# A change to a kernel

A Trainium2 kernel in raw Bass. Each change is traced through the code before it is run; then its result is given, and at the end why.

## The inputs

From the reference program:

~~~python
kernel_name = 'mk_gnn_resnorm_d1_gnn_r8_35aaa1'
_drawn_inputs = setup_inputs
def setup_inputs(seed: int=0):
    np.random.seed(seed)
    _w = jnp.asarray
    def _rec_inputs():
        import jax
        import jax.numpy as jnp
        _gk = jax.random.key(seed)
        x = -0.0005121 + 1.001 * jax.random.normal(jax.random.fold_in(_gk, 1), (6250, 64), jnp.float32)
        src = jax.random.randint(jax.random.fold_in(_gk, 2), (200000,), 0, 6250, jnp.int32)
        dst = jax.random.randint(jax.random.fold_in(_gk, 3), (200000,), 0, 6250, jnp.int32)
        _o = jnp.argsort(dst, stable=True)
        src = src[_o]
        dst = dst[_o]
        edge_attr_64 = -9.77346e-05 + 0.999888 * jax.random.normal(jax.random.fold_in(_gk, 12), (200000, 64), jnp.float32)
        return (x, src, dst, edge_attr_64)
    x, src, dst, edge_attr_64 = _rec_inputs()
    def _L0_gnn_setup():
        import jax, jax.numpy as jnp
        import numpy as np
        N_NODES = 6250
        N_EDGES = 100000
        D_EDGE = 64
        D_NODE = 64
        D_IN = 2 * D_EDGE + D_NODE
        D_HID = 256
        D_OUT = 64
        key = jax.random.key(seed)
        ks = jax.random.split(key, 6)
        node_feat = jax.random.normal(ks[0], (N_NODES, D_NODE), dtype=jnp.float32)
        edge_feat = jax.random.normal(ks[1], (N_EDGES, D_EDGE), dtype=jnp.float32)
        senders = jax.random.randint(ks[2], (N_EDGES,), 0, N_NODES, dtype=jnp.int32)
        receivers = jax.random.randint(ks[3], (N_EDGES,), 0, N_NODES, dtype=jnp.int32)
        W1 = jax.random.normal(ks[4], (D_IN, D_HID), dtype=jnp.float32) * (1.0 / np.sqrt(D_IN))
        b1 = jnp.zeros((D_HID,), dtype=jnp.float32)
        W2 = jax.random.normal(ks[5], (D_HID, D_OUT), dtype=jnp.float32) * (1.0 / np.sqrt(D_HID))
        b2 = jnp.zeros((D_OUT,), dtype=jnp.float32)
        return {'node_feat': node_feat, 'edge_feat': edge_feat, 'senders': senders, 'receivers': receivers, 'W1': W1, 'b1': b1, 'W2': W2, 'b2': b2}
    _L0_gnn_all = _L0_gnn_setup()
    _L0_gnn_in = {k: v for k, v in _L0_gnn_all.items() if k in ('W1', 'b1', 'W2', 'b2')}
    del _L0_gnn_all
    return {'x': x, 'src': src, 'dst': dst, 'edge_attr_64': edge_attr_64, 'L0_gnn_W1': _L0_gnn_in['W1'], 'L0_gnn_b1': _L0_gnn_in['b1'], 'L0_gnn_W2': _L0_gnn_in['W2'], 'L0_gnn_b2': _L0_gnn_in['b2']}
def setup_inputs(seed=0):
    import zlib
    import numpy as np
    out = dict(_drawn_inputs(seed))
    spreads = {'L0_gnn_b1': (0.0, 0.355), 'L0_gnn_b2': (0.0, 0.281)}
    factors = {}
    for name, (base, spread) in spreads.items():
        noise = np.random.default_rng([zlib.crc32(name.encode()), seed]).standard_normal(out[name].shape)
        drawn = base * np.exp(spread * noise) if base else spread * noise
        out[name] = jnp.asarray(drawn.astype(out[name].dtype))
    for name, factor in factors.items():
        out[name] = (out[name] * factor).astype(out[name].dtype)
    return out
~~~

## The kernel

This version passes the check below. Parts that the changes do not touch are left out, as marked.

~~~python
from contextlib import ExitStack
import concourse.bass as bass
from concourse import mybir
from concourse.alu_op_type import AluOpType as ALU
N_NODES = 6250
N_EDGES = 200000
D = 64
D_HID = 256
P = 128
EPS = 1e-05
COLS = 16
QUAD = 4
QUADS = COLS // QUAD
CHUNK = P * COLS
N_CHUNKS = -(-N_EDGES // CHUNK)
LAST_EDGES = N_EDGES - (N_CHUNKS - 1) * CHUNK
HALVES = 2
HALF = COLS // HALVES
WINDOW = P // HALVES
# ... lines 20 to 36 left out
MINI = 4
# ... lines 38 to 41 left out
SLOT_GROUPS = -(-N_NODES // GROUP_NODES)
NODE_PAIRS = SLOT_GROUPS // 2
# ... lines 44 to 50 left out
UNIT_FROM = [TILES * u // UNITS // 2 * 2 for u in range(UNITS + 1)]
# ... lines 52 to 64 left out
BATCH_TILES = BATCH_CHUNKS * MINIS
# ... lines 66 to 72 left out
def build(nc, x, src, dst, edges, w1, b1, w2, b2, consts, out):
# ... lines 74 to 78 left out
    AX = mybir.AxisListType
# ... lines 80 to 83 left out
    with ExitStack() as ctx:
        def sb(name, shape, dt=fp32):
            return ctx.enter_context(nc.sbuf_tensor(name, shape, dt))
        def ps(name, shape):
            return ctx.enter_context(nc.psum_tensor(name, shape, fp32))
        def sem(name):
            return ctx.enter_context(nc.semaphore(name))
        cst = sb("cst", [P, 3 * P + 4 + SLOT_COLS + NODE_PAIRS + SLOT_GROUPS])
        ident = cst[:, 0:P]
        iota = cst[:, P:2 * P]
# ... lines 94 to 98 left out
        pair_first = cst[:, 3 * P + 3 + SLOT_COLS:3 * P + 3 + SLOT_COLS + NODE_PAIRS]
        group_slot = cst[:, 3 * P + 3 + SLOT_COLS + NODE_PAIRS:3 * P + 3 + SLOT_COLS + NODE_PAIRS + SLOT_GROUPS]
        minus_limit = cst[:, 3 * P + 3 + SLOT_COLS + NODE_PAIRS + SLOT_GROUPS:]
        iota_h = sb("iota_h", [P, SLOT_COLS], fp16)
        above_bf = sb("above_bf", [P, P], bf16)
        nothing = sb("nothing", [P, 6 * D], bf16)
# ... lines 105 to 114 left out
        cols_code = [sb(f"cols_code{n}", [P, N_CHUNKS, COLS], i16) for n in range(2)]
        cols_f = [sb(f"cols_f{n}", [P, N_CHUNKS, COLS]) for n in range(2)]
        lowest = sb("lowest", [N_CHUNKS, HALVES])
        highest = sb("highest", [N_CHUNKS, HALVES])
        wide = sb("wide", [N_CHUNKS, HALVES])
        diag = sb("diag", [N_CHUNKS, HALVES, N_CHUNKS])
        base = sb("base", [P, HALVES, N_CHUNKS])
        rel = sb("rel", [P, N_CHUNKS, COLS], bf16)
        win_at = sb("win_at", [1, 1 + N_CHUNKS, HALVES], i32)
        shift = sb("shift", [P, 1])
        flag_i = sb("flag_i", [P, 1], i32)
# ... lines 126 to 137 stand in the diff
        w1xo = sb("w1xo", [P, D_HID])
        fold_mat = sb("fold_mat", [P, D])
        w2s = sb("w2s", [P, 2, 2 * D])
# ... lines 141 to 148 left out
        with ExitStack() as early:
# ... lines 150 to 152 left out
            share_f = sb_early("share_f", [P, MINI, TILES])
            node_i = sb_early("node_i", [P, MINI, TILES], i32)
            slot_row = sb_early("slot_row", [1, SLOT_GROUPS, BATCH_TILES], bf16)
            from_group = sb_early("from_group", [P, MINI, SLOT_GROUPS + 1, BATCH_TILES], bf16)
            in_group = sb_early("in_group", [P, MINI, SLOT_GROUPS, BATCH_TILES], bf16)
            before = sb_early("before", [P, MINI, SLOT_GROUPS, BATCH_TILES], bf16)
            with ExitStack() as first:
                rows_i = [first.enter_context(nc.sbuf_tensor("rows_i0", [N_CHUNKS, CHUNK], i32)), rows_i1]
                rows_f = [first.enter_context(nc.sbuf_tensor(f"rows_f{n}", [N_CHUNKS, CHUNK], fp32)) for n in range(2)]
            place_flat = sb_early("place", [P, MINI, RANKS], fp16)
# ... lines 163 to 168 left out
        with ExitStack() as middle:
            def sb_middle(name, shape, dt=fp32):
                return middle.enter_context(nc.sbuf_tensor(name, shape, dt))
            with ExitStack() as sharing:
                to_slot = [sharing.enter_context(nc.sbuf_tensor(f"to_slot{m}", [P, MINI, SLOT_COLS], bf16)) for m in range(MINIS)]
                slots_out = [sharing.enter_context(nc.sbuf_tensor(f"slots_out{b}", [P, NODE_PAIRS, MINIS, SLOT_W], bf16))
# ... lines 175 to 189 left out
            sb_middle("end_sharing", [P, MINIS * MINI * SLOT_COLS // 2 + NODE_PAIRS * MINIS * SLOT_W - used])
            slots_in = [sb_middle(f"slots_in{r}", [P, PART_TILES, SLOT_W], bf16) for r in range(RING)]
            xs = sb_middle("xs", [P, N_TILES, D])
        sb("room", [P, CHUNK + 2 * MINI * TILES + (3 * MINI * RANKS + MINI * BATCH_TILES + RANKS) // 2
                    + max(3 * CHUNK, (MINI + 1) * RANKS // 2)])
        psum = ps("psum", [P, 8, 512])
# ... lines 196 to 203 stand in the diff
        s_cst = sem("s_cst")
        s_row = [sem(f"s_row{n}") for n in range(2)]
        s_w = sem("s_w")
# ... lines 207 to 222 left out
        s_rest = sem("s_rest")
        s_mid = sem("s_mid")
        s_lo = sem("s_lo")
        s_nodes = sem("s_nodes")
        s_same = sem("s_same")
        s_hot = sem("s_hot")
# ... lines 229 to 236 stand in the diff
        s_tab = [sem(f"s_tab{k}") for k in range(OUT_TABLES)]
        s_in = sem("s_in")
        s_inl = sem("s_inl")
# ... lines 240 to 255 left out
        s_folded = sem("s_folded")
# ... lines 257 to 267 left out
        s_o = sem("s_o")
        s_y = sem("s_y")
# ... lines 270 to 324 left out
        ROUNDS = -(-NODE_PAIRS // 2)
# ... lines 326 to 329 left out
        def unit_tiles(g, u, q):
            lead = 0 if (g, u) == (0, 0) else LEAD // 2 if (g, u) == LAST_UNIT else LEAD
            first = UNIT_FROM[u] + lead * q
# ... lines 333 to 363 left out
        def _(e):
# ... lines 365 to 372 left out
            def load_chunk(d, b, pads=1):
                at, parts_of = d * CHUNK, (P, P)
# ... lines 375 to 377 left out
                for h, n in enumerate(parts_of):
                    e.dma_start(feat[b][0:n, h * HALF:(h + 1) * HALF, :],
                                edges[bass.ds(at + h * HALF_EDGES, n * HALF), :].rearrange(
                                    "(p j) d -> p j d", j=HALF)).then_inc(s_feat[b], 16)
# ... lines 382 to 389 left out
            def step(c, i, b, mode, at):
                if not (isinstance(c, int) and c + 2 >= N_CHUNKS):
                    e.wait_ge(s_rest, c + 3)
                    load_chunk(c + 2, b)
                if mode.share:
                    e.wait_ge(s_slot_ev, CHUNK_ROUNDS * (at + 1) + BANKS)
# ... lines 396 to 421 left out
            with e.If(again > 0):
                def load_again(i, d, b):
                    e.wait_ge(s_rest, 2 * i + b + 1)
# ... lines 425 to 433 left out
                with e.Fori(0, N_TILES) as i:
                    e.wait_ge(s_ina, i + 1)
                    e.dma_start(in_now[:, :], in_tab[bass.ds(i * P, P), :]).then_inc(s_inl, 16)
# ... lines 437 to 450 left out
        def _(e):
# ... lines 452 to 455 left out
            def clear(table, s):
                e.dma_start(table.rearrange("(p t r) d -> p t (r d)", p=P, t=ZERO_TIMES),
                            zeros[:, :, :].to_broadcast([P, ZERO_TIMES, zeros.shape[2]])).then_inc(s, 16)
            for k in range(OUT_TABLES):
                clear(out_tab[k * TABLE_ROWS:(k + 1) * TABLE_ROWS, :], s_tab[k])
            e.memset(aggT[:, :], 0.0).then_inc(s_wadd, 1)
            def add_chunk(c, i, b, mode, at):
                e.wait_ge(s_tgt, c + 1)
                for t in range(mode.cols):
                    if t % QUAD == 0:
                        e.wait_ge(s_ev, quad_no(c, mode) + t // QUAD + 3)
                    at = bass.IndirectOffsetOnAxis(ap=target[b][:, t:t + 1], axis=0)
                    if mode.window:
# ... lines 469 to 471 left out
                        e.indirect_dma_start(out_tab, at, payload[b][:, t, :], None,
                                             element_offset=k * TABLE_ROWS * D, compute_op=ALU.add).then_inc(s_tab[k], 16)
                    else:
                        e.wait_ge(s_in, 16 * (COLS * (c - N_CHUNKS) + t + 1))
                        e.nop(nofuse=True)
                        e.indirect_dma_start(in_tab if mode is BY_DST else out_tab, at, payload[b][:, t, :], None,
                                             compute_op=ALU.add).then_inc(s_in, 16)
# ... lines 479 to 491 left out
            with e.If(again > 0):
# ... lines 493 to 497 left out
                e.wait_ge(s_in, 16 * (COLS * (N_CHUNKS + SHARE_CHUNKS) + 1))
                e.sem_inc(s_ina, 1)
            e.sem_inc(s_agg, 1)
            def group(j, g, b):
# ... lines 502 to 506 left out
                if isinstance(g, int) and g == GROUPS:
                    e.dma_start(out[NT * P:N_NODES, :], xs[0:REST, NT, :]).then_inc(s_out, 16)
# ... lines 509 to 513 left out
        def _(e):
# ... lines 515 to 536 left out
            e.dma_start(b2s[:, :], b2.rearrange("(a n) -> a n", a=1).to_broadcast([P, D])).then_inc(s_w, 16)
            def split_hi(i, c, b):
                e.wait_ge(s_feat[b], 32 * (i + 1))
                e.wait_ge(s_quad, QUADS * c + 1)
                e.activation(parts[b][:, :, 1:1 + D], feat[b][:, :, :], ACT.Copy).then_inc(s_hi, 1)
# ... lines 542 to 545 left out
            def split_mid(c, b):
                e.wait_ge(s_rest, c + 3)
                e.activation(parts[b][:, :, 1 + D:1 + 2 * D], rest[:, :, :], ACT.Copy).then_inc(s_mid, 1)
            def slots(i, s, b, rounds):
                for r in rounds:
# ... lines 551 to 554 left out
                    n = min(2, NODE_PAIRS - g)
# ... lines 556 to 558 left out
            def chunk(c, i, b, mode, at, ahead=True):
                ahead = ahead and not is_final(c)
                before = group_before(mode, at)
                if ahead and not mode.share:
                    split_hi(i + b, c + 1, 1 - b)
                if before is not None:
                    flush(before)
                for q in range(QUADS):
                    if q < len(mode.quads):
# ... lines 568 to 571 left out
                        quad = ps_pay[:, 0:n * (D + 1)].rearrange("p (t d) -> p t d", d=D + 1)
                        e.activation(payload[b][:, t:t + n, :], quad[:, :, 1:D + 1], ACT.Copy)
                        e.activation(again_sign[b][:, t:t + n], quad[:, :, 0], ACT.Sign, bias=minus_limit,
                                     scale=unweight).then_inc(s_ev, 1)
                    if mode.sums:
                        tiles_to_nodes(*at, q)
                    if before is not None and q in (1, 2):
                        put_sums(before, q - 1)
                    if ahead and not mode.share and q == 0:
                        split_mid(c + 1, 1 - b)
                    if mode.share:
                        if q == 0:
                            split_hi(i + b, c + 1, 1 - b)
                            put_nodes(at + 1, 1 - b)
                        slots(i, at, b, range(MINIS * q, MINIS * q + MINIS))
# ... lines 587 to 602 left out
            def tiles_to_nodes(g, u, q):
# ... lines 604 to 607 left out
                hi = min(tile_no(g, tiles[-1] + 1) + LEAD, NODE_PAIRS * TILES)
                mine = [divmod(n, TILES) for n in range(lo, hi) if by_scalar(n % TILES)]
                for k in range(0, len(mine), APARTS):
                    for at in mine[k:k + APARTS]:
# ... lines 612 to 620 left out
            def put_sums(g, h):
                e.wait_ge(s_fold, 2 * g + (h + 2))
                e.activation(aggT[D:2 * D, bass.ds(g * PAIR_NODES + GROUP_NODES * h, GROUP_NODES)], ps_fold,
                             ACT.Copy).then_inc(s_folded, 1)
# ... lines 625 to 655 left out
            def out_of_transposes(g, b):
                n = tiles_in(g) * P
                e.wait_ge(s_nt, g + 1)
                e.activation(xT[b][:, 0:n], bank[b][:, 0:n], ACT.Copy).then_inc(s_cat, 1)
            def group(j, g, b):
                n = tiles_in(g) * P
                e.wait_ge(s_o, g + 1)
                for m in range(2):
                    e.wait_ge(s_h, 2 * g + m + 1)
                    e.activation(hid[b][:, m, 0:n], bank[4 + m][:, 0:n], ACT.Relu,
# ... lines 666 to 672 left out
        def _(e):
# ... lines 674 to 676 left out
                ins.then_inc(s_pre, 1)
                e.wait_ge(s_pre, steps[0])
            e.memset(zeros[:, :, :], 0.0).then_inc(s_zero, 1)
# ... lines 680 to 689 stand in the diff
            def code_rows(n):
                return e.tensor_scalar(rows_code[n][:, :].rearrange("c (h j p) -> c h p j", h=HALVES, p=P),
                                       rows_i[n][:, :].rearrange("c (h p j) -> c h p j", h=HALVES, p=P), CODE, None, ALU.add)
            e.wait_ge(s_row[0], 64)
# ... lines 694 to 700 stand in the diff
            e.memset(ones_bf[:, :], 1.0)
            e.memset(slot[:, SHARE_CHUNKS, :], -1.0)
            e.memset(share_nodes[:, SHARE_CHUNKS, :, :], 0.0)
            e.memset(nothing[:, :], 0.0)
            e.tensor_copy(slot_row[:, :, :], group_slot[0:1, :].rearrange("p (g a) -> p g a", a=1).to_broadcast(
                [1, SLOT_GROUPS, BATCH_TILES])).then_inc(s_one, 1)
            for b in range(2):
                e.tensor_copy(parts[b][:, :, 0], weight.to_broadcast([P, COLS])).then_inc(s_one, 1)
            e.tensor_scalar(spare_row[:, :], part_no, float(SPARE), None, ALU.add).then_inc(s_one, 1)
            e.wait_ge(s_row[1], 64)
            halves = rows_i[1][:, :].rearrange("c (h k) -> c h k", h=HALVES)
            step(e.tensor_reduce(lowest[:, :], halves, AX.X, ALU.min))
            step(e.tensor_reduce(highest[:, :], halves, AX.X, ALU.max))
            step(e.tensor_tensor(wide[:, :], highest[:, :], lowest[:, :], ALU.subtract))
            step(e.tensor_scalar(wide[:, :], wide[:, :], WINDOW - 0.5, None, ALU.is_gt))
            for h in range(HALVES):
                last = e.tensor_scalar(diag[:, h, :], ident[0:N_CHUNKS, 0:N_CHUNKS], lowest[:, h:h + 1], None, ALU.mult)
            step(last)
            e.wait_ge(s_b, 1)
            lows = HALVES * N_CHUNKS
            step(e.tensor_copy(base[:, :, :].rearrange("p h c -> p (h c)"), bank[7][:, 0:lows]))
            step(e.tensor_copy(win_at[:, 1:, :].rearrange("p c h -> p h c"),
                               bank[7][0:1, 0:lows].rearrange("p (h c) -> p h c", h=HALVES)))
            step(e.tensor_reduce(is_wide[:, :], bank[7][:, lows:lows + HALVES], AX.X, ALU.max))
# ... lines 725 to 728 left out
            step(e.tensor_scalar(cols_code[0][:, :, :], cols_f[0][:, :, :], float(CODE), None, ALU.add))
# ... lines 730 to 737 left out
            def ranks():
# ... lines 739 to 742 left out
                for n in range(BATCHES_OF_RANKS):
# ... lines 744 to 764 left out
                    step(e.tensor_tensor(place[:, :, :, :].rearrange("p k g t -> p k (g t)"),
                                         before[:, :, :, :].rearrange("p k g t -> p k (g t)"),
                                         first_slot[:, :, :].rearrange("p (a g) t -> p a (g t)", a=1).to_broadcast(
                                             [P, MINI, RANKS]), ALU.add))
                    step(e.tensor_tensor(place[:, :, :, :], place[:, :, :, :], in_group[:, :, :, :], ALU.mult))
                    step(e.tensor_tensor(half_sum, place[:, :, 0:7, :], place[:, :, 7:14, :], ALU.add))
                    step(e.tensor_tensor(quarter_sum, half_sum[:, :, 0:3, :], half_sum[:, :, 3:6, :], ALU.add))
                    e.tensor_tensor(eighth_sum[:, :, 0, :], quarter_sum[:, :, 0, :], quarter_sum[:, :, 1, :], ALU.add)
                    step(e.tensor_tensor(eighth_sum[:, :, 1, :], quarter_sum[:, :, 2, :], half_sum[:, :, 6, :], ALU.add))
                    by_chunk = slot[:, BATCH_CHUNKS * n:BATCH_CHUNKS * (n + 1), :].rearrange("p c (m k) -> p k c m", m=MINIS)
                    eighths = [eighth_sum[:, :, h, :].rearrange("p k (c m) -> p k c m", m=MINIS) for h in range(2)]
                    for k in range(MINI):
                        last = e.tensor_tensor(by_chunk[:, k, :, :], eighths[0][:, k, :, :], eighths[1][:, k, :, :], ALU.add)
                    step(last)
                    e.wait_ge(s_totals, n + 1)
                    step(e.tensor_reduce(fullest[:, n:n + 1], all_ranks, AX.X, ALU.max))
                step(e.tensor_reduce(fullest[:, BATCHES_OF_RANKS:], fullest[:, 0:BATCHES_OF_RANKS], AX.X, ALU.max))
# ... lines 782 to 787 left out
            def split_rest(c, b):
# ... lines 789 to 791 left out
                e.tensor_tensor(rest[:, :, :], feat[b][:, :, :], parts[b][:, :, 1:1 + D],
                                ALU.subtract).then_inc(s_rest, 1)
            def split_lo(c, b):
# ... lines 795 to 813 stand in the diff
                    if k == 0:
                        e.wait_ge(s_slot, CHUNK_ROUNDS * s + ROUNDS * (m + 1))
                        e.nop(nofuse=True)
                    last = e.tensor_scalar(to_slot[m][:, k, :], iota_h[:, :],
                                           slot[:, bass.ds(s, 1), MINI * m + k:MINI * m + k + 1].rearrange("p a k -> p (a k)"),
                                           None, ALU.is_equal)
                if MINI - 1 in columns:
                    last.then_inc(s_to_slot, 1)
            def relative(g, p):
                e.wait_ge(s_slot_in[p % RING], g * (16 * (PARTS // RING)) + 16 * (p // RING + 1))
                e.nop(nofuse=True)
                n = PART_FROM[p + 1] - PART_FROM[p]
                e.scalar_tensor_tensor(slot_rel[p % RING][:, 0:n], slots_in[p % RING][:, 0:n, 3 * D],
                                       pair_first[:, bass.ds(g, 1)], slots_in[p % RING][:, 0:n, 3 * D + 1],
                                       ALU.subtract, ALU.add).then_inc(s_slot_rel, 1)
            def tiles_to_nodes(g, tiles):
                for i in tiles:
# ... lines 831 to 834 left out
                    if i == PART_FROM[p]:
                        if p + 1 < PARTS:
                            relative(g, p + 1)
                        elif g + 1 < NODE_PAIRS:
# ... lines 839 to 841 left out
                        continue
                    e.wait_ge(s_tile, tile_no(g, i) + 1)
# ... lines 844 to 853 stand in the diff
                n = mode.cols
                first = mode.only
                ins = e.scalar_tensor_tensor(target[b][:, first:n], again_sign[b][:, first:n], spare_row[:, 0:1],
                                             cols_f[mode.n][:, bass.ds(d, 1), first:n].rearrange("p a j -> p (a j)"),
                                             ALU.mult, ALU.max)
                if first:
                    ins = e.tensor_copy(target[b][:, 0:first], spare_row[:, 0:1].to_broadcast([P, first]))
                ins.then_inc(s_tgt, 1)
            def pad(c):
                e.wait_ge(s_rest, c + 1)
                e.memset(feat[1][:, HALF:COLS, :], 0.0).then_inc(s_pad, 1)
            def same_nodes(c, b, d, mode, q):
                t, n = mode.quads[q]
                e.wait_ge(s_nodes, quad_no(c, mode) + q + 1)
                own = cols_code[mode.n][:, bass.ds(d, 1), t:t + n].bitcast(bf16).rearrange(
                    "p a (j k) -> p (a j) k", k=1).to_broadcast([P, n, P])
                e.tensor_tensor(same[quad_buf(q, b, mode)][:, 0:n, :],
                                ps_nodes[:, 0:n * P].rearrange("p (j k) -> p j k", k=P),
                                own, ALU.is_equal).then_inc(s_same, 1)
            def summing_chunk(c, i, b, mode, g, u):
# ... lines 874 to 889 stand in the diff
                            split_lo(c + 1, 1 - b)
                        late = 2 * LEAD if ahead else LEAD
# ... lines 892 to 894 left out
                    else:
                        tiles_to_nodes(g, tiles)
# ... lines 897 to 914 stand in the diff
                to_slots(s + 1, 0, (1, 2, 3))
            def chunk(c, i, b, mode, at, d=None, ahead=True):
                if mode.share:
                    sharing_chunk(c, i, b, mode, at)
                    return
                d = c if d is None else d
                if mode.sums:
# ... lines 922 to 939 stand in the diff
            def prologue(c):
                split_rest(c, 0)
# ... lines 942 to 944 left out
            ranks()
            e.memset(xs[96:P, NT, :], 0.0).then_inc(s_xz, 1)
# ... lines 947 to 955 stand in the diff
                e.wait_ge(s_codes, 1)
                prologue(2 * PAIRS)
# ... lines 958 to 970 left out
                e.wait_ge(s_wadd, HALVES * (N_CHUNKS + 1) + 2)
                with e.Fori(0, N_TILES) as i:
                    e.wait_ge(s_inT, i + 1)
                    cols = aggT[0:D, bass.ds(i * P, P)]
                    e.scalar_tensor_tensor(cols, bank[0][0:D, 0:P], is_wide[0:D, 0:1], cols, ALU.mult, ALU.add).then_inc(s_ina, 1)
                e.wait_ge(s_ina, N_TILES + 1)
            e.wait_ge(s_wadd, HALVES * (N_CHUNKS + 1) + 2)
            e.sem_inc(s_in_ready, 1)
            e.sem_inc(s_tail, 1)
            def sum_tables(j, g, b):
                n = tiles_in(g)
                e.tensor_copy(x_out[b][:, 0:n, 0:D], tile_cols(xs, g, n)).then_inc(s_xg, 1)
                e.wait_ge(s_load[b], 16 * OUT_TABLES * (j + 1))
                e.tensor_reduce(x_out[b][:, 0:n, D:2 * D],
                                tabs[b][:, :, 0:n * D].rearrange("p k (r d) -> p r d k", d=D),
                                AX.X, ALU.add).then_inc(s_sum, 1)
            def group(j, g, b):
                n = tiles_in(g)
                e.wait_ge(s_o, g + 3)
                e.tensor_tensor(y_sum[:, 0:n, :], tile_cols(xs, g, n),
                                bank[6 + b][:, 0:n * P].rearrange("p (t d) -> p t d", d=P)[:, :, 0:D],
                                ALU.add).then_inc(s_y, 1)
                e.wait_ge(s_y, g + 3)
                e.tensor_tensor(y[:, 0:n, :], y_sum[:, 0:n, :],
                                b2s[:, :].rearrange("p (a d) -> p a d", a=1).to_broadcast([P, n, D]),
                                ALU.add).then_inc(s_yb, 1)
# ... lines 997 to 1001 left out
                e.nop(nofuse=True)
# ... lines 1003 to 1006 left out
                e.tensor_scalar(var_eps[:, 0:n], mv[:, 0:n, 1], EPS, None, ALU.add).then_inc(s_ag, 1)
# ... lines 1008 to 1023 left out
        def _(e):
            for w, (n, a, z) in enumerate(TBATCH):
# ... lines 1026 to 1031 left out
                for j in range(a, z):
                    last = e.transpose(bank[w % 4][:, (j - a) * N_CHUNKS:(j - a + 1) * N_CHUNKS],
                                       rows_f[n][:, j // HALF * HALF_EDGES + j % HALF:(j // HALF + 1) * HALF_EDGES:HALF], ident[0:N_CHUNKS, 0:N_CHUNKS])
# ... lines 1035 to 1037 left out
            lows = HALVES * N_CHUNKS
            e.matmul(bank[7][:, 0:lows], ones[0:N_CHUNKS, :], diag[:, :, :].rearrange("p h c -> p (h c)"), start=True, stop=True)
            e.matmul(bank[7][:, lows:lows + HALVES], ones[0:N_CHUNKS, :], wide[:, :], start=True, stop=True).then_inc(s_b, 1)
            e.wait_ge(s_te, 2 * BATCHES)
            e.wait_ge(s_pre, PRE_EARLY)
            def ranks():
                pieces = [(a, min(512, RANKS - a)) for a in range(0, RANKS, 512)]
                flat = [in_group[:, k, :, :].rearrange("p g t -> p (g t)") for k in range(MINI)]
                first_slots = slot_row[:, :, :].rearrange("p g t -> p (g t)")
                for n in range(BATCHES_OF_RANKS):
                    e.wait_ge(s_pre, PRE_GROUPS[n])
                    for j, (a, w) in enumerate(pieces):
                        for k in range(MINI):
                            e.matmul(bank[4 + j][:, 0:w], above_bf[:, :], flat[k][:, a:a + w], start=(k == 0), stop=False)
                        last = e.matmul(bank[4 + j][:, 0:w], ones_bf[0:1, :], first_slots[:, a:a + w], start=False, stop=True)
                    last.then_inc(s_ranks, 1)
                    e.wait_ge(s_first, n + 1)
                    for j, (a, w) in enumerate(pieces):
                        for k in range(MINI):
                            last = e.matmul(bank[4 + j][:, 0:w], ones_bf[:, :], flat[k][:, a:a + w], start=(k == 0),
# ... lines 1058 to 1068 stand in the diff
                         start=True, stop=True).then_inc(s_nodes, 1)
            def slot_round(s, b, r):
                m, first = r // ROUNDS, 2 * (r % ROUNDS)
# ... lines 1072 to 1074 left out
                if first == 0:
                    e.wait_ge(s_to_slot, MINIS * s + m + 1)
                for g in range(first, min(first + 2, NODE_PAIRS)):
                    o = g % 2 * SLOT_W
                    for k in range(MINI):
                        last = e.matmul(ps_share[r % BANKS][:, o:o + SLOT_W], to_slot[m][:, k, g * P:(g + 1) * P],
                                        parts[b][:, SHARE_FROM + MINI * m + k, 1:], start=(k == 0), stop=(k == MINI - 1))
                last.then_inc(s_slot, 1)
            def sum_tiles(g, i):
# ... lines 1084 to 1102 left out
                            product(j, k, h, 0, slice(D * k, D * (k + 1)), j == 0, j == TILES - 1)
                for j in both:
                    cols = slice(D * (j % 2), D * (j % 2 + 1))
                    for h in range(2):
                        last = product(j, 2, h, 2, cols, j < 2, j >= TILES - 2)
                last.then_inc(s_tile, 2)
            def fold(g, h):
                if h == 0:
                    e.wait_ge(s_flush, g + 2)
                e.wait_ge(s_folded, 2 * g + (h + 1))
                e.matmul(ps_fold, fold_mat[:, :], halves_sum[h][:, :], start=True, stop=False)
                e.matmul(ps_fold, fold_mat[:, :], halves_sum[2 + h][:, :], start=False, stop=True).then_inc(s_fold, 1)
            def chunk(c, i, b, mode, at, d=None):
                d = c if d is None else d
                before = group_before(mode, at)
                if not mode.window:
                    spread(d, 0, mode.n)
                e.wait_ge(s_lo, c + 1)
                for q in range(QUADS):
                    if q < len(mode.quads):
# ... lines 1123 to 1127 left out
                        for j in range(n):
                            t = t0 + j
                            o = j * (D + 1)
                            w = same[quad_buf(q, b, mode)][:, j, :]
                            e.matmul(ps_pay[:, o:o + D + 1], w, parts[b][:, t, 0:1 + D], start=True, stop=False)
                            for k in (1, 2):
# ... lines 1134 to 1141 stand in the diff
                        fold(before, q - 1)
                    if mode.share:
# ... lines 1144 to 1162 stand in the diff
            sharing_loop(e, chunk)
# ... lines 1164 to 1170 stand in the diff
                with e.Fori(PAIRS, 2 * PAIRS) as i:
                    for b in range(2):
# ... lines 1173 to 1176 left out
                with e.Fori(0, N_TILES) as i:
                    e.wait_ge(s_inl, 16 * i + 16)
                    e.wait_ge(s_ina, i + 1)
                    e.nop(nofuse=True)
                    e.transpose(bank[0][0:D, 0:P], in_now[:, :], ident).then_inc(s_inT, 1)
            e.sem_inc(s_tail, 1)
            def transposes(g, b):
# ... lines 1184 to 1186 left out
                for t in range(n):
                    last = e.transpose(bank[b][:, t:n * P:n], x_out[b][:, t, :], ident)
                last.then_inc(s_nt, 1)
            def hidden(g, b):
                n = tiles_in(g)
                e.wait_ge(s_cat, g + 1)
                for m in range(2):
                    if not isinstance(g, int) or g > 0:
                        e.wait_ge(s_relu, 2 * g + m - 1)
                    h = bank[4 + m][:, 0:n * P]
                    e.matmul(h, w1io[:, m * P:(m + 1) * P], aggT[:, bass.ds(g * (GT * P), n * P)],
                             start=True, stop=False)
                    e.matmul(h, w1xo[:, m * P:(m + 1) * P], xT[b][:, 0:n * P], start=False, stop=True).then_inc(s_h, 1)
            def group(j, g, b):
# ... lines 1201 to 1206 left out
                e.wait_ge(s_y, g + 1)
# ... lines 1208 to 1211 left out
                last.then_inc(s_o, 1)
# ... lines 1213 to 1215 left out
            e.wait_ge(s_folded, 2 * NODE_PAIRS + 1)
# ... lines 1217 to 1241 left out
~~~

## The check

Each version is built for the chip and then run in the instruction-level simulator with its race detector on. The run must end, and the outputs must be finite and agree with the reference within bounds. A version can fail by a data race, a semaphore race, a deadlock, NaN or inf, wrong values, a read of memory that it has not written, or a refusal by the build. The simulator fills memory that was never written with NaN and refuses most reads of bytes that still belong to an earlier tile.

## Change 1, to the kernel above

~~~diff
--- before.py
+++ after.py
@@ -126,12 +126,11 @@
         feat = [sb(f"feat{b}", [P, COLS, D]) for b in range(2)]
         rest = sb("rest", [P, COLS, D])
         parts = [sb(f"parts{b}", [P, COLS, 1 + SLOT_W], bf16) for b in range(2)]
-        iota_bf = sb("iota_bf", [P, P], bf16)
         same = [sb(f"same{b}", [P, QUAD, P], bf16) for b in range(2)]
-        onehot = [sb(f"onehot{b}", [P, COLS, P], bf16) for b in range(2)]
+        onehot = [sb(f"onehot{b}", [P, COLS // 2, WINDOW, 2], bf16) for b in range(2)]
+        iota_twice = sb("iota_twice", [P, WINDOW, 2], bf16)
         payload = [sb(f"payload{b}", [P, COLS, D]) for b in range(2)]
         again_sign = [sb(f"again_sign{b}", [P, COLS]) for b in range(2)]
-        win_sum = [sb(f"win_sum{b}", [P, D]) for b in range(2)]
         aggT = sb("aggT", [2 * D, TABLE_ROWS])
         target = [sb(f"target{b}", [P, COLS], i32) for b in range(2)]
         w1io = sb("w1io", [P, D_HID])
@@ -196,8 +195,7 @@
         bank = [psum[:, n, :] for n in range(8)]
         ps_nodes = bank[0]
         ps_pay = bank[1]
-        ps_win = bank[2]
-        ps_winT = bank[3][0:D, 0:P]
+        ps_win = [[bank[2][D * h:D * (h + 1), WINDOW * b:WINDOW * (b + 1)] for h in range(HALVES)] for b in range(2)]
         ps_share = bank[4:8]
         ps_fold = bank[3][D:2 * D, 0:HOT]
         all_ranks = psum[:, 4:8, :].rearrange("p a k -> p (a k)")[:, 0:RANKS]
@@ -229,8 +227,6 @@
         s_pay = sem("s_pay")
         s_quad = sem("s_quad")
         s_ev = sem("s_ev")
-        s_wsum = sem("s_wsum")
-        s_wT = sem("s_wT")
         s_wadd = sem("s_wadd")
         s_tgt = sem("s_tgt")
         s_free = sem("s_free")
@@ -680,10 +676,8 @@
             e.memset(ones[:, :], 1.0).then_inc(s_one, 1)
             e.memset(minus_half[:, :], -0.5)
             e.memset(w2s[:, :, D:2 * D], 0.0)
-            for b in range(2):
-                e.memset(onehot[b][:, :, :], 0.0)
             step(e.memset(win_at[:, :, :], 0))
-            for s, first in ((s_wsum, 1), (s_wadd, 1), (s_rest, 2), (s_y, 2), (s_o, 2), (s_quad, QUADS + 1),
+            for s, first in ((s_wadd, 1), (s_rest, 2), (s_y, 2), (s_o, 2), (s_quad, QUADS + 1),
                              (s_tile, OH_BUFS), (s_slot, CHUNK_ROUNDS), (s_slot_ev, BANKS), (s_flush, 1), (s_fold, 1), (s_folded, 1), (s_to_node_act, 1),
                              (s_slot_out[0], 16), (s_slot_out[1], 16)):
                 e.sem_inc(s, first)
@@ -694,7 +688,7 @@
             step(code_rows(0))
             e.wait_ge(s_cst, 16)
             e.tensor_copy(ident_bf[:, :], ident).then_inc(s_one, 1)
-            e.tensor_copy(iota_bf[:, :], iota)
+            e.tensor_copy(iota_twice[:, :, :], iota[:, 0:WINDOW].rearrange("p (n k) -> p n k", k=1).to_broadcast([P, WINDOW, 2]))
             e.tensor_copy(iota_h[:, :], iota_slots)
             e.tensor_copy(above_bf[:, :], above)
             e.tensor_tensor(fold_mat[:, :], ident[:, 0:D], ident[:, D:2 * D], ALU.add)
@@ -795,19 +789,24 @@
                 e.wait_ge(s_mid, c + 1)
                 e.tensor_tensor(parts[b][:, :, 1 + 2 * D:1 + 3 * D], rest[:, :, :],
                                 parts[b][:, :, 1 + D:1 + 2 * D], ALU.subtract).then_inc(s_lo, 1)
-            def add_window(c, d, h):
-                at = e.value_load(win_at[0:1, bass.ds(d, 1), h:h + 1].rearrange("p a k -> p (a k)"),
-                                  min_val=0, max_val=N_NODES)
+            def windows(d):
+                _, ats = nc.values_load_multi_w_load_instructions(
+                    win_at[0:1, bass.ds(d, 1), :].rearrange("p a k -> p (a k)"), engines=[mybir.EngineType.DVE],
+                    min_val=0, max_val=N_NODES)
+                return ats
+            def add_window(c, b, ats, h):
                 if h == 0:
-                    e.wait_ge(s_wT, c + 1)
+                    e.wait_ge(s_quad, QUADS * c + 5)
                 e.wait_ge(s_wadd, HALVES * c + h + 2)
+                at = ats[h]
                 e.tensor_tensor(aggT[0:D, bass.ds(at, WINDOW)], aggT[0:D, bass.ds(at, WINDOW)],
-                                ps_winT[:, WINDOW * h:WINDOW * (h + 1)], ALU.add).then_inc(s_wadd, 1)
+                                ps_win[1 - b][h], ALU.add).then_inc(s_wadd, 1)
             def hot(b, d, h):
-                own = rel[:, bass.ds(d, 1), HALF * h:HALF * (h + 1)].rearrange("p a (j k) -> p (a j) k", k=1)
-                e.tensor_tensor(onehot[b][:, HALF * h:HALF * (h + 1), WINDOW * h:WINDOW * (h + 1)],
-                                own.to_broadcast([P, HALF, WINDOW]),
-                                iota_bf[:, 0:WINDOW].rearrange("p (a k) -> p a k", a=1).to_broadcast([P, HALF, WINDOW]),
+                own = rel[:, bass.ds(d, 1), HALF * h:HALF * (h + 1)].rearrange("p a (j k w) -> p (a j) k w", k=1, w=2)
+                pairs = HALF // 2
+                e.tensor_tensor(onehot[b][:, pairs * h:pairs * (h + 1), :, :],
+                                own.to_broadcast([P, pairs, WINDOW, 2]),
+                                iota_twice[:, :, :].rearrange("p (a n) w -> p a n w", a=1).to_broadcast([P, pairs, WINDOW, 2]),
                                 ALU.is_equal).then_inc(s_hot, 1)
             def to_slots(s, m, columns):
                 for k in columns:
@@ -844,10 +843,6 @@
                     k = i - PART_FROM[p]
                     e.tensor_scalar(to_node[:, node_buf(g, i), :], iota_h[:, 0:HOT], slot_rel[p % RING][:, k:k + 1], None,
                                     ALU.is_equal).then_inc(s_to_node, 1)
-            def read_window(c, b):
-                e.wait_ge(s_quad, QUADS * c + 5)
-                e.tensor_reduce(win_sum[1 - b][:, :], ps_win[:, 0:3 * D].rearrange("p (k d) -> p d k", k=3),
-                                AX.X, ALU.add).then_inc(s_wsum, 1)
             def targets(c, b, d, mode):
                 e.wait_ge(s_ev, quad_no(c, mode) + len(mode.quads) + 2)
                 e.wait_ge(s_free, c + 1)
@@ -874,16 +869,16 @@
                 ahead = not is_final(c)
                 if c + 2 == N_CHUNKS - 1:
                     pad(c + 2)
+                ats = windows(c)
                 e.wait_ge(s_quad, QUADS * c + 1)
                 for q in range(QUADS):
                     tiles = unit_tiles(g, u, q)
                     same_nodes(c, b, c, mode, q)
-                    if q < HALVES:
-                        hot(b, c, q)
                     if q == 0:
-                        read_window(c, b)
+                        for h in range(HALVES):
+                            hot(b, c, h)
                     if q in (1, 2):
-                        add_window(c, c, q - 1)
+                        add_window(c, b, ats, q - 1)
                     if q == QUADS - 1:
                         tiles_to_nodes(g, tiles[0:LEAD])
                         if ahead:
@@ -897,18 +892,17 @@
                     if q == 0 and ahead:
                         split_rest(c + 1, 1 - b)
             def sharing_chunk(c, i, b, mode, s):
+                ats = windows(c)
                 e.wait_ge(s_quad, QUADS * c + 1)
                 same_nodes(c, b, c, mode, 0)
-                hot(b, c, 0)
-                to_slots(s, 1, (0, 1))
-                read_window(c, b)
-                to_slots(s, 1, (2, 3))
-                hot(b, c, 1)
+                for h in range(HALVES):
+                    hot(b, c, h)
+                to_slots(s, 1, range(MINI))
                 targets(c, b, c, mode)
-                add_window(c, c, 0)
+                add_window(c, b, ats, 0)
+                add_window(c, b, ats, 1)
                 to_slots(s, 2, (0,))
                 split_rest(c + 1, 1 - b)
-                add_window(c, c, 1)
                 to_slots(s, 2, (1, 2, 3))
                 to_slots(s + 1, 0, (0,))
                 split_lo(c + 1, 1 - b)
@@ -922,18 +916,18 @@
                     summing_chunk(c, i, b, mode, *at)
                     return
                 if mode.window:
+                    ats = windows(c)
                     e.wait_ge(s_quad, QUADS * c + 1)
                 for q in range(QUADS):
                     if q < len(mode.quads):
                         same_nodes(c, b, d, mode, q)
-                    if mode.window and q < HALVES:
-                        hot(b, d, q)
                     if mode.window and q == 0:
-                        read_window(c, b)
+                        for h in range(HALVES):
+                            hot(b, d, h)
                     if ahead and q == 0:
                         split_rest(c + 1, 1 - b)
                     if mode.window and q in (1, 2):
-                        add_window(c, c, q - 1)
+                        add_window(c, b, ats, q - 1)
                     if ahead and q == 2:
                         split_lo(c + 1, 1 - b)
                 targets(c, b, d, mode)
@@ -947,9 +941,9 @@
             to_slots(0, 0, range(MINI))
             sharing_loop(e, chunk)
             summing_loop(e, chunk)
-            read_window(N_CHUNKS, 0)
+            ats = windows(N_CHUNKS)
             for h in range(HALVES):
-                add_window(N_CHUNKS, N_CHUNKS, h)
+                add_window(N_CHUNKS, 0, ats, h)
             again = e.value_load(flag_i[0:1, 0:1], min_val=0, max_val=1)
             with e.If(again > 0):
                 e.tensor_scalar(cols_code[1][:, :, :], cols_f[1][:, :, :], float(CODE), None, ALU.add).then_inc(s_codes, 1)
@@ -1058,11 +1052,18 @@
                                             stop=(k == MINI - 1))
                     last.then_inc(s_totals, 1)
                 e.wait_ge(s_pre, PRE_FLAG)
-            def window_to_columns(c, b):
-                e.wait_ge(s_wsum, c + 2)
-                e.wait_ge(s_wadd, HALVES * c + 2)
-                e.nop(nofuse=True)
-                e.transpose(ps_winT, win_sum[1 - b][:, :], ident).then_inc(s_wT, 1)
+            def sum_windows(c, b, q):
+                if q == 0:
+                    e.wait_ge(s_hot, HALVES * (c + 1))
+                    e.wait_ge(s_wadd, HALVES * c + 2)
+                    e.nop(nofuse=True)
+                for j in range(2 * q, 2 * q + 2):
+                    for k in range(3):
+                        for h in range(HALVES):
+                            t = HALF * h + j
+                            last = e.matmul(ps_win[b][h], parts[b][:, t, 1 + k * D:1 + (k + 1) * D], onehot[b][:, t // 2, :, t % 2],
+                                            start=(j == 0 and k == 0), stop=(j == HALF - 1 and k == 2))
+                last.then_inc(s_quad, 1)
             def spread(d, q, n):
                 row = ident_bf[0:N_CHUNKS, bass.ds(d, 1)].to_broadcast([N_CHUNKS, P])
                 e.matmul(ps_nodes[:, :], row, rows_code[n][:, QUAD * P * q:QUAD * P * (q + 1)].bitcast(bf16),
@@ -1134,8 +1135,6 @@
                                 last = e.matmul(ps_pay[:, o + 1:o + D + 1], w,
                                                 parts[b][:, t, 1 + k * D:1 + (k + 1) * D], start=False, stop=(k == 2))
                         last.then_inc(s_pay, 1)
-                    if mode.window and q == 0:
-                        window_to_columns(c, b)
                     if mode.window and not is_final(c) and q == QUADS - 1:
                         spread(c + 1, 0, mode.n)
                     if before is not None and q in (1, 2):
@@ -1144,19 +1143,13 @@
                         for r in range(MINIS * q, MINIS * q + MINIS):
                             slot_round(at, b, r)
                     if mode.window:
-                        if q % (QUADS // HALVES) == 0:
-                            e.wait_ge(s_hot, HALVES * c + q // (QUADS // HALVES) + 1)
-                        for j in range(QUAD):
-                            t = QUAD * q + j
-                            last = e.matmul(ps_win[:, 0:3 * D], onehot[b][:, t, :], parts[b][:, t, 1:1 + 3 * D],
-                                            start=(t == 0), stop=(t == COLS - 1))
-                        last.then_inc(s_quad, 1)
+                        sum_windows(c, b, q)
                         if mode.sums:
                             for i in unit_tiles(*at, q)[::2]:
                                 sum_tiles(at[0], i)
                     else:
                         e.drain().then_inc(s_quad, 1)
-            e.matmul(ps_win[:, 0:3 * D], nothing[:, 0:P], nothing[:, 0:3 * D], start=True, stop=True)
+            e.matmul(bank[2][:, 0:2 * WINDOW], nothing[:, 0:P], nothing[:, 0:2 * WINDOW], start=True, stop=True)
             spread(0, 0, 0)
             early_chunks(chunk)
             ranks()
@@ -1164,7 +1157,6 @@
             summing_loop(e, chunk)
             for h in range(2):
                 fold(NODE_PAIRS - 1, h)
-            window_to_columns(N_CHUNKS, 0)
             again = e.value_load(flag_i[0:1, 0:1], min_val=0, max_val=1)
             with e.If(again > 0):
                 e.wait_ge(s_codes, 1)
~~~

### Trace

1. The hunks, in order.
- Buffers: `iota_bf` and `win_sum` go. `onehot[b]` becomes [P, 8, 64, 2] bf16 and `iota_twice` [P, 64, 2] is new.
- PSUM: `ps_win` (all of bank 2, 3*D columns) and `ps_winT` (bank 3, partitions 0-63) become four regions of bank 2. `ps_win[b][h]` is partitions 64h..64h+63, fp32 columns 64b..64b+63.
- Semaphores: `s_wsum` and `s_wT` go, with the preset of `s_wsum`. The onehot memsets go.
- `iota_bf` copy becomes the `iota_twice` copy.
- `add_window` takes preloaded `ats`, waits `s_quad` instead of `s_wT`, and reads `ps_win[1 - b][h]`. `hot` gets a paired layout.
- `read_window` goes.
- The summing, sharing and plain chunks load `windows(c)`, issue both `hot` first, then both `add_window`. The tail does the same for N_CHUNKS.
- PE: `window_to_columns` becomes `sum_windows`, with `parts` stationary and `onehot` moving. The zero matmul covers bank 2 columns 0-127, and the final transpose goes.

2. Layout of `hot`. HALF = 8, so `(j k w)` with k=1, w=2 gives j=4. `own` is [P, 4, 1, 2], broadcast to [P, 4, 64, 2]. Output pairs are 4h..4h+3. Element [pair, n, w] is rel[8h+2j+w] == n. PE reads `onehot[b][:, t // 2, :, t % 2]` with t = 8h+j. For t=0 this is pair 0, w 0; for t=9, pair 4, w 1; for t=15, pair 7, w 1. All 16 columns are written by the two calls, so losing the zero memset exposes no unwritten byte. `iota_twice[p, n, w]` = iota[n], written in the preamble from `cst` after `e.wait_ge(s_cst, 16)`, with many stepped DVE instructions following before the first `hot`.

3. Matmul operands. Stationary `parts[b][:, t, 1 + k*D : 1 + (k+1)*D]` is [128, 64] bf16. Moving is [128, 64] bf16 with step 2. Output is [64, 64] fp32 at start partition 0 or 64, both 32-aligned column positions. 64 columns fit the bank. The result is features by window nodes, which is the orientation of `aggT[0:D, at:at+64]`, so the transpose is not needed.

4. Do the accumulation groups damage each other? The h=0 group owns quadrants 0 and 1, the h=1 group quadrants 2 and 3, and the Trainium skill's PSUM page makes groups in different quadrants independent. Each h starts at j=0, k=0 in q=0 and ends at j=7, k=2 in q=3, since `range(2 * q, 2 * q + 2)` covers j 0..7. A start for b=1 clears the bits of the b=0 columns in that bank, but b=0 is a finished group by then and its data stays. The arithmetic is sound.

5. Semaphore counts. `s_quad` is preset to 5 and gains 4 per chunk: 4c+5 after chunk c-1. `e.wait_ge(s_quad, QUADS * c + 5)` therefore means that chunk c-1's sums have landed. For c=0 the preset satisfies it. The reading is still after the zero matmul, because `same_nodes` waited for `s_nodes` from a `spread` issued behind it and matmuls complete in order. For c=98 the wait is 397, after chunk 97.
`s_wadd`: preset 1 plus the gpsimd memset gives 2. `add_window(c, h)` waits 2c+h+2 and leaves 2c+h+3. PE waits `HALVES * c + 2`: 2 at c=0, 4 at c=1, 102 at c=50, 196 at c=97. This means that the adds in chunk c-1 are finished.
`s_hot` at 2(c+1) needs both calls of chunk c, which both precede `add_window` in every variant.

6. Reuse of bytes. PE chunk c writes `ps_win[b]`, last written by chunk c-2 and read by `add_window(c-1)`. Step 5's wait covers exactly that. `hot(c)` rewrites `onehot[b]` after `e.wait_ge(s_quad, QUADS * c + 1)`, the end of chunk c-2. Final: c=98, b=0 reads `ps_win[1]`, filled by chunk 97 with b=1. `windows(98)` reads the last of 99 entries of `win_at`, in bounds. Byte for byte, nothing overlaps unordered.

7. Could anything deadlock? DVE at chunk c needs `s_quad` 4c+1, then `s_nodes`, then issues both `hot`. PE q=0 needs those and the previous chunk's adds. In `sharing_chunk` the adds come after `targets`, which waits for PE and ACT on chunk c; PE's own `s_wadd` wait asks only for 2c+2, from chunk c-1. No cycle closes here.

8. Which PE waits went with the removed blocks? `window_to_columns` held `e.wait_ge(s_wsum, c + 2)` at q=0, ahead of the window matmuls. So the DVE read of bank 2 ended before PE wrote bank 2 again. Does the new code keep such an order? Take c=1, b=1. DVE: `hot(1,0)`, `hot(1,1)`, `s_hot` = 4, then at q=1 `add_window(1, 1, ats, 0)` reads `ps_win[0][0]`: bank 2, partitions 0-63, columns 0-63. PE: `s_hot` ≥ 4 and `s_wadd` ≥ 4 hold, so `sum_windows(1, 1, 0)` writes `ps_win[1][0]`: bank 2, partitions 0-63, columns 64-127. Neither waits for the other. The add waits for `s_quad` ≥ 9, reached at the end of chunk 0, and PE waits for `s_wadd` ≥ 4, reached by chunk 0's adds.

9. Does another chain order them? The `same_nodes` for q=1 waits `s_nodes` from a `spread`; the printed `spread` for the next chunk stands before `sum_windows`, and the in-chunk one is in left-out lines. Even an order against the q=0 matmuls leaves those of q=1 free to run beside the reads. In the sharing chunk `targets` waits for the pay matmuls of the last quad, but `sum_windows(c, b, 0)` follows them in PE order and is unordered with both adds. So each window chunk has an unordered pair in one bank and the same quadrants, 0-1 for h=0 and 2-3 for h=1.

10. Does disjointness of columns save it? The Trainium skill's PSUM page says no: a TensorE write and a VectorE read in one bank × quadrant collide even at disjoint columns, raising PSUM_COLLISION and returning wrong data. The printed old split of bank 3, `ps_winT` at partitions 0-63 and `ps_fold` at 64-127, was in different quadrants and hence safe. The new split by b is by columns only.

11. Operands of `add_window`. At h=1 the PSUM input starts at partition 64 while the SBUF input and output start at 0. Only one input is SBUF and one PSUM, so the two-SBUF-input hang condition does not apply. `hot` has both inputs at partition 0. Per-partition space shrinks: onehot drops 4096 bytes and win_sum 512, while iota_twice equals iota_bf. The register loader's internals are not printed.

12. Weighing. The arithmetic, counts and byte-level reuse hold. The fault that remains is the pair from step 8, the DVE read of `ps_win[1 - b][h]` against the PE write of `ps_win[b][h]` in bank 2, unordered from chunk 0 on. The forecast is a PSUM bank conflict reported as a data race. The doubt is whether the detector judges by bank or by bytes; by bytes, the version would pass.

Verdict before the run: it fails with a data race (chance of passing: 36 in 100).

### Result

The version failed with a data race.

~~~text
PsumBankConflict: PSUM bank conflict (core 0): DVE READ(psum) and the earlier PE WRITE(psum) both use PSUM bank 2, partitions 0-31, and nothing orders them: the earlier instruction is PE instruction #60 and engine DVE is only synchronized with PE instructions through #37.
Prior Instruction I-10803 :  PE Matmult out=[dt.float32@psum_set+1024:[[4096, 64], [1, 64]]] in=[dt.bfloat16@onehot0_set+1:[[1024, 128], [2, 64]], dt.bfloat16@parts0_set+324:[[3120, 128], [1, 64]]] start_tensor_calc=False stop_tensor_calc=False tile_size=(128, 64) tile_position=(0, 0) 
Current Instruction I-5573 : DVE TensorTensor out=[dt.float32@aggT_set:R[DVE_tmp_5576][[6400, 64], [1, 64]]] in=[dt.float32@aggT_set:R[DVE_tmp_5576][[6400, 64], [1, 64]], dt.float32@psum_set+1088:[[4096, 64], [1, 64]]] op=AluOpType.add  update:S[s_wadd]++1
~~~

## Trying a fix

Step 8 found this pair. In the message `DVE READ` at `psum_set+1088` is `ps_win[1][0]`; prior `PE WRITE` #60 at `psum_set+1024` is `ps_win[0][0]`, both on bank 2, partitions 0-31. Buffers need separate banks: bank 3's lower half, freed by `ps_winT`, serves, with one `h` group open at once.

~~~diff
--- before.py
+++ after.py
@@ -196,5 +196,5 @@
         ps_nodes = bank[0]
         ps_pay = bank[1]
-        ps_win = [[bank[2][D * h:D * (h + 1), WINDOW * b:WINDOW * (b + 1)] for h in range(HALVES)] for b in range(2)]
+        ps_win = [[bank[2 + b][0:D, WINDOW * h:WINDOW * (h + 1)] for h in range(HALVES)] for b in range(2)]
         ps_share = bank[4:8]
         ps_fold = bank[3][D:2 * D, 0:HOT]
@@ -1058,10 +1058,9 @@
                     e.wait_ge(s_wadd, HALVES * c + 2)
                     e.nop(nofuse=True)
-                for j in range(2 * q, 2 * q + 2):
+                for t in range(QUAD * q, QUAD * (q + 1)):
+                    h, j = divmod(t, HALF)
                     for k in range(3):
-                        for h in range(HALVES):
-                            t = HALF * h + j
-                            last = e.matmul(ps_win[b][h], parts[b][:, t, 1 + k * D:1 + (k + 1) * D], onehot[b][:, t // 2, :, t % 2],
-                                            start=(j == 0 and k == 0), stop=(j == HALF - 1 and k == 2))
+                        last = e.matmul(ps_win[b][h], parts[b][:, t, 1 + k * D:1 + (k + 1) * D], onehot[b][:, t // 2, :, t % 2],
+                                        start=(j == 0 and k == 0), stop=(j == HALF - 1 and k == 2))
                 last.then_inc(s_quad, 1)
             def spread(d, q, n):
@@ -1150,5 +1149,5 @@
                     else:
                         e.drain().then_inc(s_quad, 1)
-            e.matmul(bank[2][:, 0:2 * WINDOW], nothing[:, 0:P], nothing[:, 0:2 * WINDOW], start=True, stop=True)
+            e.matmul(bank[3][0:D, 0:2 * WINDOW], nothing[:, 0:D], nothing[:, 0:2 * WINDOW], start=True, stop=True)
             spread(0, 0, 0)
             early_chunks(chunk)
~~~

The add of one chunk reads one bank while PE fills the other; `ps_fold` keeps bank 3's upper quadrants. Finishing `h` 0 before `h` 1 starts protects its written-bits, and the second start leaves finished data. Chunk 0 reads `ps_win[1]`, so bank 3 is the one zeroed. Semaphore counts stay. The risks are left-out uses of bank 3 and a fault hidden behind the first; the old `ps_winT` footprint makes the former small. Chance of passing: 83 in 100.

The patched version failed with a data race.

~~~text
RaceCondition: Single-core race (core 0)
WRITE(x_out0) without proper synchronization with prior op READ(apart) which is Activation instruction #2184, but this WRITE is only synchronized with Activation instructions through #2177.
Prior Instruction I-5116 : ACT Activation wait:S[s_tile]>=1716 out=[dt.bfloat16@to_node_set+4928:[[10752, 128], [1, 448]]] in=[dt.bfloat16@apart_set+448:[[896, 128], [1, 448]], 1, -1, 0] func=ActivationFunctionType.Relu  update:S[s_to_node_act]++1
Current Instruction I-10461 : DVE TensorCopy wait:S[s_w]>=96 out=[dt.float32@x_out0_set:[[512, 128], [128, 4], [1, 64]]] in=[dt.float32@xs_set:[[3136, 128], [1, 256]]]  update:S[s_xg]++1
~~~

### A second try, on top of the first

The bank 2 conflict is gone; another fault it hid now shows. DVE's `x_out0` write in `sum_tables` overlays `apart`, whose ACT reader is #2184; DVE knows ACT through #2177. Formerly the tail's `add_window` waited for `s_wT` from `window_to_columns(N_CHUNKS, 0)`, issued on PE after `fold(NODE_PAIRS - 1, h)`, and that fold waits for `s_flush` and `s_folded`, likely past ACT's last tiles. The change removed this transpose; the tail's new `s_quad` wait is 4 * 98 + 5 = 397, met at the end of chunk 97's sums, before the last folds. DVE must again wait for those folds. `s_fold` starts at 1 and gains 2 per pair, so its final count is `2 * NODE_PAIRS + 1`. Waiting before the tail's adds also restores the order behind DVE's `s_in_ready` and `s_tail`.

~~~diff
--- before.py
+++ after.py
@@ -942,4 +942,5 @@
             sharing_loop(e, chunk)
             summing_loop(e, chunk)
+            e.wait_ge(s_fold, 2 * NODE_PAIRS + 1)
             ats = windows(N_CHUNKS)
             for h in range(HALVES):
~~~

The wait hands DVE the PE order through the last fold, and with it the ACT work that fold waited for, as the removed transpose did. The count is the one that `put_sums(NODE_PAIRS - 1, 1)` also needs, so it is reached; the old tail already stood behind the same folds, so no new cycle is expected. The risk left is a later overlay, or a value fault not yet reached by the run. Chance of passing: 87 in 100.

The patched version passed the check.

The run confirms both repairs together. The first was also run alone and met the second fault; the second was not run alone, and nothing was run on a chip. The first try's "Buffers need separate banks" is stricter than the rule: separate quadrants of one bank would also keep the two engines apart. Two banks separate TensorE's sums from VectorE's reads, and the `s_fold` wait restores the order the dropped transpose gave, so both faults are cured. Given up is the interleaving of the two `h` groups in separate column tiles. That `s_flush` lies past ACT's last tiles was inferred from left-out lines, and marked "likely".

## Why change 1 failed

Two engines in one bank × quadrant collide even at disjoint columns, by the Trainium skill's PSUM page. Before the change, the `s_wsum` wait in `window_to_columns` held TensorE until VectorE had read bank 2. A chip would be harmed whenever the accesses overlap in time, with wrong reads and an error status (not run).

The second fault follows another rule: a buffer laid over an earlier one may be written only after the earlier one's last reader, and the writing engine must be ordered behind that reader, here through some chain of waits. The dropped final transpose carried that chain: it stood on PE behind the last folds, and VectorE's tail waited for its `s_wT`. The new tail wait on `s_quad` counts only window sums, which end sooner. `s_fold` at its final count gives the chain back.

The trace in hindsight. The forecast was right about the first fault. Step 8 decided it by asking which order the removed `s_wsum` wait had given. The result settles step 12's doubt: in PSUM the detector judges two engines' accesses by bank and quadrant, not by bytes. Steps 4 and 5 hold.

Step 6 is false in "Byte for byte, nothing overlaps unordered", and step 12 repeats it: `x_out0` lies over `apart`, and VectorE's write was not ordered behind ACT's last read. Step 12's "by bytes, the version would pass" is false for the same reason: this overlay would have failed it. Step 8 asked only which PE waits had gone. VectorE's `s_wT` wait went too, and at the tail it had carried more than the transpose's own data. The first try's forecast named a hidden fault as a risk, but the run had to show it.

Step 1 is false in "The tail does the same for N_CHUNKS": the tail loads windows and issues two adds, but no `hot`. This has no effect on either finding.

Step 9 rested partly on the left-out in-chunk `spread`; its fallback to q=1 was sound, yet the message shows that even a q=0 matmul is unordered.

To carry over. When a change splits one PSUM bank by columns into double buffers, check that any two engines' accesses to the two halves are ordered wherever they share a quadrant. Waits that protect only the bytes are not enough. For each dropped wait, check also what else stood behind it, such as the last reads and writes of memory that is reused later.
